# DLRM tower in raw Bass: order of the z split on ScalarE and VectorE within a 512-sample window, and the second layer's semaphore waits on TensorE

A Trainium2 kernel in raw Bass, reviewed for correctness before it was run.

## The reference

~~~python
import numpy as np
import jax
import jax.numpy as jnp
def _softmax(x, axis=-1):
    return jax.nn.softmax(x, axis=axis)
def _gelu(x):
    return jax.nn.gelu(x, approximate=True)
def _silu(x):
    return jax.nn.silu(x)
def _sigmoid(x):
    return jax.nn.sigmoid(x)
def _layernorm(x, axis=-1, eps=1e-05):
    m = jnp.mean(x, axis=axis, keepdims=True)
    v = jnp.var(x, axis=axis, keepdims=True)
    return (x - m) / jnp.sqrt(v + eps)
def _scatter_add(tgt, idx, src, axis=0):
    return tgt.at[idx].add(src)
def _segment_sum(src, seg, n):
    return jax.ops.segment_sum(src, seg, n)
kernel_name = 'mk_dlrm_tower_d1_rec_r8_702ea5'
def setup_inputs(seed: int=0):
    np.random.seed(seed)
    _w = jnp.asarray
    def _rec_inputs():
        import jax
        import jax.numpy as jnp
        _tk = jax.random.key(seed)
        ids = jnp.stack([jax.random.randint(jax.random.fold_in(_tk, 200 + f), (2048,), 0, v, jnp.int32) for f, v in enumerate([1250, 12500, 1250, 125000, 1250, 1250, 1000, 1000, 12500, 1000, 1000, 1000, 1000, 1250, 12500, 1000, 1000, 12500, 12500, 1000, 12500, 1250, 1000, 1250, 1250, 12500])], axis=1)
        tbl_0 = 0.05 * jax.random.normal(jax.random.fold_in(_tk, 500 + 0), (1250, 128), jnp.float32)
        tbl_1 = 0.05 * jax.random.normal(jax.random.fold_in(_tk, 500 + 1), (12500, 128), jnp.float32)
        tbl_2 = 0.05 * jax.random.normal(jax.random.fold_in(_tk, 500 + 2), (1250, 128), jnp.float32)
        tbl_3 = 0.05 * jax.random.normal(jax.random.fold_in(_tk, 500 + 3), (125000, 128), jnp.float32)
        tbl_4 = 0.05 * jax.random.normal(jax.random.fold_in(_tk, 500 + 4), (1250, 128), jnp.float32)
        tbl_5 = 0.05 * jax.random.normal(jax.random.fold_in(_tk, 500 + 5), (1250, 128), jnp.float32)
        tbl_6 = 0.05 * jax.random.normal(jax.random.fold_in(_tk, 500 + 6), (1000, 128), jnp.float32)
        tbl_7 = 0.05 * jax.random.normal(jax.random.fold_in(_tk, 500 + 7), (1000, 128), jnp.float32)
        tbl_8 = 0.05 * jax.random.normal(jax.random.fold_in(_tk, 500 + 8), (12500, 128), jnp.float32)
        tbl_9 = 0.05 * jax.random.normal(jax.random.fold_in(_tk, 500 + 9), (1000, 128), jnp.float32)
        tbl_10 = 0.05 * jax.random.normal(jax.random.fold_in(_tk, 500 + 10), (1000, 128), jnp.float32)
        tbl_11 = 0.05 * jax.random.normal(jax.random.fold_in(_tk, 500 + 11), (1000, 128), jnp.float32)
        tbl_12 = 0.05 * jax.random.normal(jax.random.fold_in(_tk, 500 + 12), (1000, 128), jnp.float32)
        tbl_13 = 0.05 * jax.random.normal(jax.random.fold_in(_tk, 500 + 13), (1250, 128), jnp.float32)
        tbl_14 = 0.05 * jax.random.normal(jax.random.fold_in(_tk, 500 + 14), (12500, 128), jnp.float32)
        tbl_15 = 0.05 * jax.random.normal(jax.random.fold_in(_tk, 500 + 15), (1000, 128), jnp.float32)
        tbl_16 = 0.05 * jax.random.normal(jax.random.fold_in(_tk, 500 + 16), (1000, 128), jnp.float32)
        tbl_17 = 0.05 * jax.random.normal(jax.random.fold_in(_tk, 500 + 17), (12500, 128), jnp.float32)
        tbl_18 = 0.05 * jax.random.normal(jax.random.fold_in(_tk, 500 + 18), (12500, 128), jnp.float32)
        tbl_19 = 0.05 * jax.random.normal(jax.random.fold_in(_tk, 500 + 19), (1000, 128), jnp.float32)
        tbl_20 = 0.05 * jax.random.normal(jax.random.fold_in(_tk, 500 + 20), (12500, 128), jnp.float32)
        tbl_21 = 0.05 * jax.random.normal(jax.random.fold_in(_tk, 500 + 21), (1250, 128), jnp.float32)
        tbl_22 = 0.05 * jax.random.normal(jax.random.fold_in(_tk, 500 + 22), (1000, 128), jnp.float32)
        tbl_23 = 0.05 * jax.random.normal(jax.random.fold_in(_tk, 500 + 23), (1250, 128), jnp.float32)
        tbl_24 = 0.05 * jax.random.normal(jax.random.fold_in(_tk, 500 + 24), (1250, 128), jnp.float32)
        tbl_25 = 0.05 * jax.random.normal(jax.random.fold_in(_tk, 500 + 25), (12500, 128), jnp.float32)
        _rk = jax.random.fold_in(_tk, 7)
        r_dense_x = -0.000514642 + 1.00011 * jax.random.normal(jax.random.fold_in(_rk, 101), (2048, 128), jnp.float32)
        W_top1 = 0.0456912 * jax.random.normal(jax.random.fold_in(_tk, 801), (479, 512), jnp.float32)
        W_top2 = 0.0441942 * jax.random.normal(jax.random.fold_in(_tk, 802), (512, 256), jnp.float32)
        W_top3 = 0.0625 * jax.random.normal(jax.random.fold_in(_tk, 803), (256, 1), jnp.float32)
        b_top1 = jnp.zeros((512,), jnp.float32)
        b_top2 = jnp.zeros((256,), jnp.float32)
        return (r_dense_x, ids, tbl_0, tbl_1, tbl_2, tbl_3, tbl_4, tbl_5, tbl_6, tbl_7, tbl_8, tbl_9, tbl_10, tbl_11, tbl_12, tbl_13, tbl_14, tbl_15, tbl_16, tbl_17, tbl_18, tbl_19, tbl_20, tbl_21, tbl_22, tbl_23, tbl_24, tbl_25, W_top1, b_top1, W_top2, b_top2, W_top3)
    r_dense_x, ids, tbl_0, tbl_1, tbl_2, tbl_3, tbl_4, tbl_5, tbl_6, tbl_7, tbl_8, tbl_9, tbl_10, tbl_11, tbl_12, tbl_13, tbl_14, tbl_15, tbl_16, tbl_17, tbl_18, tbl_19, tbl_20, tbl_21, tbl_22, tbl_23, tbl_24, tbl_25, W_top1, b_top1, W_top2, b_top2, W_top3 = _rec_inputs()
    def _L0_rec_setup():
        import jax, jax.numpy as jnp
        import numpy as np
        F = 26
        D = 128
        B = 2048
        _TRIU_I, _TRIU_J = np.triu_indices(F + 1, k=1)
        _TRIU_I = jnp.asarray(_TRIU_I)
        _TRIU_J = jnp.asarray(_TRIU_J)
        key = jax.random.key(seed)
        k1, k2 = jax.random.split(key)
        sparse_x = jax.random.normal(k1, (B, F, D), dtype=jnp.float32)
        dense_x = jax.random.normal(k2, (B, D), dtype=jnp.float32)
        return {'sparse_x': sparse_x, 'dense_x': dense_x}
    _L0_rec_all = _L0_rec_setup()
    _L0_rec_in = {k: v for k, v in _L0_rec_all.items() if k in ()}
    del _L0_rec_all
    return {'r_dense_x': r_dense_x, 'ids': ids, 'tbl_0': tbl_0, 'tbl_1': tbl_1, 'tbl_2': tbl_2, 'tbl_3': tbl_3, 'tbl_4': tbl_4, 'tbl_5': tbl_5, 'tbl_6': tbl_6, 'tbl_7': tbl_7, 'tbl_8': tbl_8, 'tbl_9': tbl_9, 'tbl_10': tbl_10, 'tbl_11': tbl_11, 'tbl_12': tbl_12, 'tbl_13': tbl_13, 'tbl_14': tbl_14, 'tbl_15': tbl_15, 'tbl_16': tbl_16, 'tbl_17': tbl_17, 'tbl_18': tbl_18, 'tbl_19': tbl_19, 'tbl_20': tbl_20, 'tbl_21': tbl_21, 'tbl_22': tbl_22, 'tbl_23': tbl_23, 'tbl_24': tbl_24, 'tbl_25': tbl_25, 'W_top1': W_top1, 'b_top1': b_top1, 'W_top2': W_top2, 'b_top2': b_top2, 'W_top3': W_top3}
def reference(r_dense_x, ids, tbl_0, tbl_1, tbl_2, tbl_3, tbl_4, tbl_5, tbl_6, tbl_7, tbl_8, tbl_9, tbl_10, tbl_11, tbl_12, tbl_13, tbl_14, tbl_15, tbl_16, tbl_17, tbl_18, tbl_19, tbl_20, tbl_21, tbl_22, tbl_23, tbl_24, tbl_25, W_top1, b_top1, W_top2, b_top2, W_top3):
    import jax
    import jax.numpy as jnp
    def _L0_rec_ref(sparse_x, dense_x):
        import jax, jax.numpy as jnp
        import numpy as np
        F = 26
        D = 128
        B = 2048
        _TRIU_I, _TRIU_J = np.triu_indices(F + 1, k=1)
        _TRIU_I = jnp.asarray(_TRIU_I)
        _TRIU_J = jnp.asarray(_TRIU_J)
        combined = jnp.concatenate([sparse_x, dense_x[:, None, :]], axis=1)
        interact = jnp.einsum('bfd,bgd->bfg', combined, combined)
        return interact[:, _TRIU_I, _TRIU_J]
    e = jnp.stack([tbl_0[ids[:, 0]], tbl_1[ids[:, 1]], tbl_2[ids[:, 2]], tbl_3[ids[:, 3]], tbl_4[ids[:, 4]], tbl_5[ids[:, 5]], tbl_6[ids[:, 6]], tbl_7[ids[:, 7]], tbl_8[ids[:, 8]], tbl_9[ids[:, 9]], tbl_10[ids[:, 10]], tbl_11[ids[:, 11]], tbl_12[ids[:, 12]], tbl_13[ids[:, 13]], tbl_14[ids[:, 14]], tbl_15[ids[:, 15]], tbl_16[ids[:, 16]], tbl_17[ids[:, 17]], tbl_18[ids[:, 18]], tbl_19[ids[:, 19]], tbl_20[ids[:, 20]], tbl_21[ids[:, 21]], tbl_22[ids[:, 22]], tbl_23[ids[:, 23]], tbl_24[ids[:, 24]], tbl_25[ids[:, 25]]], axis=1)
    z = _L0_rec_ref(e, r_dense_x)
    z = z.reshape(z.shape[0], -1)
    h = jnp.concatenate([z, r_dense_x], axis=1)
    h = jnp.maximum(h @ W_top1 + b_top1, 0.0)
    h = jnp.maximum(h @ W_top2 + b_top2, 0.0)
    y = h @ W_top3
    return y
_drawn_inputs = setup_inputs
def setup_inputs(seed=0):
    import zlib
    import numpy as np
    out = dict(_drawn_inputs(seed))
    spreads = {'b_top1': (0.0, 0.1), 'b_top2': (0.0, 0.1)}
    factors = {}
    for name, (base, spread) in spreads.items():
        noise = np.random.default_rng([zlib.crc32(name.encode()), seed]).standard_normal(out[name].shape)
        drawn = base * np.exp(spread * noise) if base else spread * noise
        out[name] = jnp.asarray(drawn.astype(out[name].dtype))
    for name, factor in factors.items():
        out[name] = (out[name] * factor).astype(out[name].dtype)
    return out
~~~

## The kernel before

This version failed with a data race:

~~~text
PsumBankConflict: PSUM bank conflict (core 0): PE WRITE(ps_l0) and the earlier Activation READ(ps_l0) both use PSUM bank 6, partitions 0-31, and nothing orders them: the earlier instruction is Activation instruction #85 and engine PE is only synchronized with Activation instructions through #83. Two engines may not access one 2048-byte PSUM bank within the same 32-partition quadrant at the same time, reads included and whether or not their bytes overlap (here partitions 0-127 on Activation and 0-127 on PE): the bank is one single-ported RAM per partition and the hardware does not arbitrate. On trn2 the NEFF runs to completion and NRT reports TRAINIUM_NC_ERROR_TYPE_PSUM_COLLISION (NRT_EXEC_COMPLETED_WITH_ERR, code 1004), a colliding read can return corrupted data and a colliding Activation or DVE write is mostly dropped; measured for every pairing of a PE write, an Activation read or write and a DVE read or write in one block, clean across quadrants and across banks. Order the two with a semaphore wait, or put them on different banks. (neuron-cc's scheduler fences such pairs, in a pass concourse does not run; Tile serializes the accesses to each PSUM bank.)
Prior Instruction I-1537 : ACT Activation out=[dt.float32r@h1h_set+256:[[1024, 128], [1, 256]]] in=[dt.float32@ps_l0_set+256:[[512, 128], [1, 256]], dt.float32@b1_sb_set+1:[[4, 128], [1, 1]], 1, 0] func=ActivationFunctionType.Relu  update:S[h1_h]++1
[cut]
~~~

~~~python
from contextlib import ExitStack
import concourse.bass as bass
from concourse import mybir
F32 = mybir.dt.float32
F32R = mybir.dt.float32r
I32 = mybir.dt.int32
I16 = mybir.dt.int16
ALU = mybir.AluOpType
ACT = mybir.ActivationFunctionType
B, D, F = 2048, 128, 26
NF = F + 1
H1, H2 = 512, 256
P = 128
TILE = P
STEP = 2 * TILE
TILES, STEPS = B // TILE, B // STEP
N1, N2 = H1 // P, H2 // P
OH_FIELDS = (6, 7, 9, 10, 11, 12, 15, 16, 19, 22)
OH_ROWS = 1000
NOH = len(OH_FIELDS)
KT = -(-OH_ROWS // P)
WIDE = 4 * TILE
WIDES = B // WIDE
BUFS = 4
SLOTS = 5
GATHERED = tuple(f for f in range(F) if f not in OH_FIELDS)
NG = len(GATHERED)
NV = NG + 1
SLOT_OF = (F,) + GATHERED + OH_FIELDS
QF = 4
QUADS = [range(a, min(NV, a + QF)) for a in range(0, NV, QF)]
NQ = len(QUADS)
assert NOH == 2 * SLOTS
S4, SM, HALF_P = 4, 2, 64
GROUPS = TILE // S4
BANKG = 8
GBANKS = GROUPS // BANKG
GCOLS = SM * NF
DQ, DB = 4, 3
LAST_D = DQ * DB + 1
LAST_N = NF // DB
KZ = DQ * NF + LAST_N
ROW_J = NF + LAST_D
Z_DMAS = DQ + DB
TURN_DMAS = 2 * S4
assert NF * (NF - 1) // 2 == NF * LAST_D and LAST_N * DB == NF and KZ <= P
def chunk_rows(k):
    return min(P, OH_ROWS - P * k)
def tower_kernel(nc, x, ids_g, ids_oh, gathered, oh_tables, w1_pairs, w1_dense, w2, w3, b1, b2, out):
    ctx = ExitStack()
    with ctx:
        sb = lambda name, shape, dt=F32: ctx.enter_context(nc.sbuf_tensor(name, shape, dt))
        ps = lambda name, shape: ctx.enter_context(nc.psum_tensor(name, shape, F32))
        sem = lambda name: ctx.enter_context(nc.semaphore(name))
        ident = sb("ident", [P, P])
        row_i = sb("row_i", [P, KT], I32)
        row_of = sb("row_of", [P, KT])
        tab = sb("tab", [P, NOH, 2, KT, D], F32R)
        w1_sb = sb("w1_sb", [P, 2, DB + 1, H1], F32R)
        w2_sb = sb("w2_sb", [P, 2, N1, H2], F32R)
        w3_sb = sb("w3_sb", [P, N2])
        b1_sb = sb("b1_sb", [P, N1])
        b2_sb = sb("b2_sb", [P, N2])
        idx = sb("idx", [P, TILES, NG], I32)
        rows = [sb(f"rows{u}", [P, NV, D]) for u in range(2)]
        ids_b = sb("ids_b", [P, SLOTS, WIDE], I16)
        onehot = [sb(f"onehot{r}", [P, WIDE], F32R) for r in range(BUFS)]
        emb = sb("emb", [P, WIDE, NF])
        gram = sb("gram", [P, SM, NF, GROUPS])
        NSTAGE = 9
        with nc.sbuf_tensor("stage", [P, NSTAGE, 512], F32) as stage:
            pass
        zh = sb("zh", [P, 2, S4, DB, GROUPS], F32R)
        zl = sb("zl", [P, 2, S4, DB, GROUPS], F32R)
        xh = sb("xh", [P, STEP], F32R)
        xl = sb("xl", [P, STEP], F32R)
        h1 = sb("h1", [P, N1 // 2, STEP])
        h1h = sb("h1h", [P, N1, STEP], F32R)
        h1l = sb("h1l", [P, N1, STEP], F32R)
        assert N2 == N1 // 2
        h2 = h1
        y_sb = sb("y_sb", [1, STEP])
        turn = [nc.dram_tensor(f"turn{u}", (S4 * NF, ROW_J * GROUPS), F32) for u in range(2)]
        ps_t = [ps(f"ps_t{i}", [P, QF, TILE]) for i in range(2)]
        ps_g = [ps(f"ps_g{i}", [P, 512]) for i in range(2)]
        ps_o = [ps(f"ps_o{i}", [P, WIDE]) for i in range(2)]
        ps_l = [ps(f"ps_l{i}", [P, 2, STEP]) for i in range(2)]
        consts_made = sem("consts_made")
        small_in = sem("small_in")
        idx_in = [sem(f"idx_in{i}") for i in range(2)]
        ids_in = [sem(f"ids_in{o}") for o in range(SLOTS)]
        x_in = [sem(f"x_in{u}") for u in range(2)]
        rows_in = [[sem(f"rows_in{u}_{k}") for k in range(NQ)] for u in range(2)]
        chunk_in = [sem(f"chunk_in{r}") for r in range(NSTAGE)]
        chunk_h = sem("chunk_h")
        chunk_l = sem("chunk_l")
        gram_zeroed = sem("gram_zeroed")
        onehot_made = sem("onehot_made")
        onehot_used = sem("onehot_used")
        unit_kept = sem("unit_kept")
        quad_turned = sem("quad_turned")
        quad_kept = sem("quad_kept")
        gram_done = sem("gram_done")
        gram_kept = [sem(f"gram_kept{h}") for h in range(2)]
        turn_out = [sem(f"turn_out{u}") for u in range(2)]
        z_in = [sem(f"z_in{u}") for u in range(2)]
        z_h = sem("z_h")
        z_l = sem("z_l")
        x_h = sem("x_h")
        x_l = sem("x_l")
        w1_done = sem("w1_done")
        w1_last = sem("w1_last")
        h1_h = sem("h1_h")
        h1_l = sem("h1_l")
        w2_done = sem("w2_done")
        h2_made = sem("h2_made")
        w3_done = sem("w3_done")
        y_made = sem("y_made")
        y_out = sem("y_out")
        block = ctx.enter_context(nc.Block())
        f32 = lambda ap: ap.bitcast(F32)
        x_t = x.rearrange("(t p) d -> t p d", p=TILE)
        chunks = []
        for n in range(NOH):
            for ks in (range(0, KT // 2), range(KT // 2, KT)):
                chunks.append((n, ks))
        TAB_CHUNKS = len(chunks)
        chunks += [("w1", b) for b in range(DB + 1)] + [("w2", a) for a in range(2)]
        NCHUNKS = len(chunks)
        LOADS = [sum(1 for k in ks if chunk_rows(k) < P) + 1 if n not in ("w1", "w2") else 1 for n, ks in chunks]
        def stage_of(c):
            return stage[:, c % NSTAGE, :]
        def chunk_count(c):
            return 16 * sum(LOADS[b] for b in range(c + 1) if b % NSTAGE == c % NSTAGE)
        def chunk_parts(c):
            n, ks = chunks[c]
            at = stage_of(c)
            if n == "w1":
                kz = P if ks == DB else KZ
                src = w1_dense if ks == DB else w1_pairs[:, ks, :]
                return [(src, at[0:kz, :], w1_sb[0:kz, 0, ks, :], w1_sb[0:kz, 1, ks, :])]
            if n == "w2":
                cs = slice(ks * N1 // 2, (ks + 1) * N1 // 2)
                at = at.rearrange("p (c n) -> p c n", n=H2)
                return [(w2[:, cs, :], at, w2_sb[:, 0, cs, :], w2_sb[:, 1, cs, :])]
            full = [k for k in ks if chunk_rows(k) == P]
            at = at.rearrange("p (k d) -> p k d", d=D)
            a, b = full[0], full[-1] + 1
            pieces = [(oh_tables[n][P * a:P * b, :].rearrange("(k p) d -> p k d", p=P), at[:, 0:b - a, :],
                       tab[:, n, 0, a:b, :], tab[:, n, 1, a:b, :])]
            for k in ks:
                r = chunk_rows(k)
                if r < P:
                    pieces.append((oh_tables[n][P * k:P * k + r, :], at[0:r, k - a, :],
                                   tab[0:r, n, 0, k, :], tab[0:r, n, 1, k, :]))
            return pieces
        def unit_at(w, o):
            return w * NOH + o
        def fill_at(w, o, k):
            return (w * NOH + o) * KT + k
        def quad_at(tile, k):
            return tile * NQ + k
        def at_tile(tile):
            return TILE * (tile % (WIDE // TILE))
        def x_of(t):
            at = at_tile(2 * t)
            return emb[:, at:at + STEP, :].rearrange("p (u g s) f -> p u s g f", u=2, s=S4)[:, :, :, :, 0]
        def by_strip(ap):
            return ap.rearrange("p (u s g) -> p u s g", s=S4, g=GROUPS)
        def strip_at(s):
            return HALF_P * (s // SM) + NF * (s % SM), s % SM
        def strip_out(u, s):
            p, c = strip_at(s)
            to = turn[u].ap().rearrange("(s i) n -> s i n", s=S4)
            own = gram[p:p + NF, c].rearrange("p j g -> p (j g)")
            return [(own, to[s, :, 0:NF * GROUPS]), (own[:, 0:LAST_D * GROUPS], to[s, :, NF * GROUPS:])]
        def z_back(u):
            row = ROW_J * GROUPS
            to = f32(zl[:, u]).rearrange("p s d g -> p s (d g)")
            return [(bass.AP(turn[u], (DB * q + 1) * GROUPS, [[row + GROUPS, NF], [NF * row, S4], [1, DB * GROUPS]]),
                     to[NF * q:NF * (q + 1), :, :]) for q in range(DQ)] + [
                    (bass.AP(turn[u], LAST_D * GROUPS + LAST_N * blk * (row + GROUPS),
                             [[row + GROUPS, LAST_N], [NF * row, S4], [1, GROUPS]]),
                     f32(zl[DQ * NF:KZ, u, :, blk, :])) for blk in range(DB)]
        def last_bank(n):
            return (ps_o[0][:], ps_o[1][:], ps_t[0][:, 0:2, :].rearrange("p a b -> p (a b)"),
                    ps_t[1][:, 0:2, :].rearrange("p a b -> p (a b)"))[n][:, 0:STEP]
        def gram_of(h):
            return gram[0:P].rearrange("p s j g -> p (s j) g")[:, :, BANKG * h:BANKG * (h + 1)]
        def products_of(h):
            return ps_g[h % 2][0:P, 0:BANKG * GCOLS].rearrange("p (g c) -> p c g", c=GCOLS)
        @block.gpsimd
        def _(pool):
            nc.gpsimd.memset(ident[:], 0.0).then_inc(consts_made, 1)
            nc.gpsimd.iota(row_i[:], pattern=[[P, KT]], base=0, channel_multiplier=1).then_inc(consts_made, 1)
            pool.wait_ge(consts_made, 2)
            nc.gpsimd.affine_select(out=ident[:], in_=ident[:], compare_op=ALU.not_equal, fill=1.0, base=0,
                                    pattern=[[-1, P]], channel_multiplier=1).then_inc(consts_made, 1)
            def gather(tile):
                u = tile % 2
                if tile < 2:
                    pool.wait_ge(idx_in[tile], 16)
                for k, slots in enumerate(QUADS):
                    if tile >= 2:
                        pool.wait_ge(quad_turned, quad_at(tile - 2, k) + 1)
                    for v in slots:
                        if SLOT_OF[v] == F:
                            continue
                        nc.gpsimd.indirect_dma_start(
                            out=rows[u][:, v, :], out_offset=None, in_=gathered[GATHERED.index(SLOT_OF[v])],
                            in_offset=bass.IndirectOffsetOnAxis(ap=idx[:, tile, v - 1:v], axis=0),
                        ).then_inc(rows_in[u][k], 16)
            for tile in range(TILES):
                gather(tile)
        @block.sync
        def _(sp):
            def load_x(tile):
                u = tile % 2
                if tile >= 2:
                    sp.wait_ge(quad_turned, quad_at(tile - 2, 0) + 1)
                sp.dma_start(rows[u][:, 0, :], x_t[tile]).then_inc(x_in[u], 16)
            def load_ids(w, o):
                n = unit_at(w, o)
                if n >= SLOTS:
                    sp.wait_ge(onehot_made, KT * (n - SLOTS + 1))
                sp.dma_start(ids_b[:, n % SLOTS, :], ids_oh[o, WIDE * w:WIDE * (w + 1)].partition_broadcast(P)
                             ).then_inc(ids_in[n % SLOTS], 16)
            def load_chunk(c):
                if c >= NSTAGE:
                    sp.wait_ge(chunk_l, c - NSTAGE + 1)
                for src, at, _, _ in chunk_parts(c):
                    sp.dma_start(at, src).then_inc(chunk_in[c % NSTAGE], 16)
            def spread(tile):
                u = tile % 2
                for h in range(2):
                    sp.wait_ge(gram_kept[h], GBANKS // 2 * (tile + 1))
                if tile >= 2:
                    sp.wait_ge(z_in[u], Z_DMAS * 16 * (tile // 2))
                for s in range(S4 // 2 if tile == TILES - 1 else S4):
                    for src, to in strip_out(u, s):
                        sp.dma_start(to, src).then_inc(turn_out[u], 16)
            def fetch_z(tile):
                u = tile % 2
                t = tile // 2
                if t:
                    sp.wait_ge(w1_done, 2 * t)
                else:
                    sp.wait_ge(chunk_l, NCHUNKS)
                sp.wait_ge(turn_out[u], TURN_DMAS * 16 * (tile // 2 + 1))
                for src, to in z_back(u)[:DQ] if tile == TILES - 1 else z_back(u):
                    sp.dma_start(to, src).then_inc(z_in[u], 16)
            def store_y(t):
                sp.wait_ge(y_made, t + 1)
                sp.dma_start(out.rearrange("b o -> o b")[:, STEP * t:STEP * (t + 1)], y_sb[:]).then_inc(y_out, 16)
            sp.dma_start(idx[:, 0, :], ids_g[:, 0, :]).then_inc(idx_in[0], 16)
            for c in range(4):
                load_chunk(c)
            sp.dma_start(idx[:, 1:, :], ids_g[:, 1:, :]).then_inc(idx_in[1], 16)
            load_x(0)
            for c in range(4, NCHUNKS):
                load_chunk(c)
                if c == 10:
                    load_x(1)
                if c >= 12 and c % 2 == 0 and c < 12 + 2 * SLOTS:
                    load_ids(0, SLOTS + (c - 12) // 2)
            load_x(2)
            load_x(3)
            spread(0)
            fetch_z(0)
            spread(1)
            fetch_z(1)
            for o in range(SLOTS):
                load_ids(1, o)
            load_x(4)
            spread(2)
            load_x(5)
            fetch_z(2)
            for w in range(1, WIDES):
                a = 4 * w
                spread(a - 1)
                load_ids(w, SLOTS)
                fetch_z(a - 1)
                load_ids(w, SLOTS + 1)
                load_x(a + 2)
                store_y(2 * w - 2)
                load_ids(w, SLOTS + 2)
                load_ids(w, SLOTS + 3)
                load_x(a + 3)
                load_ids(w, SLOTS + 4)
                spread(a)
                fetch_z(a)
                spread(a + 1)
                fetch_z(a + 1)
                store_y(2 * w - 1)
                if w + 1 < WIDES:
                    for o in range(SLOTS):
                        load_ids(w + 1, o)
                    load_x(a + 4)
                spread(a + 2)
                if w + 1 < WIDES:
                    load_x(a + 5)
                fetch_z(a + 2)
            spread(TILES - 1)
            fetch_z(TILES - 1)
            store_y(STEPS - 2)
            store_y(STEPS - 1)
            sp.wait_ge(y_out, 16 * STEPS)
        @block.scalar
        def _(act):
            def chunk(c):
                act.wait_ge(chunk_in[c % NSTAGE], chunk_count(c))
                for _, at, hi, _ in chunk_parts(c):
                    last = nc.scalar.copy(hi, at)
                last.then_inc(chunk_h, 1)
            def keep_unit(w, o):
                n = unit_at(w, o)
                act.wait_ge(onehot_used, KT * (n + 1))
                nc.scalar.copy(emb[:, :, NV + o], ps_o[n % 2][:]).then_inc(unit_kept, 1)
            def keep_quad(tile, k):
                m = quad_at(tile, k)
                a, b = QUADS[k][0], QUADS[k][-1] + 1
                cols = slice(at_tile(tile), at_tile(tile) + TILE)
                act.wait_ge(quad_turned, m + 1)
                nc.scalar.copy(emb[:, cols, a:b], ps_t[m % 2][:, 0:b - a, :].rearrange("p f b -> p b f")
                               ).then_inc(quad_kept, 1)
            def keep_gram(tile):
                if tile:
                    act.wait_ge(turn_out[(tile - 1) % 2], TURN_DMAS * 16 * ((tile + 1) // 2))
                for h in range(1, GBANKS, 2):
                    act.wait_ge(gram_done, GBANKS * tile + h + 1)
                    nc.scalar.copy(gram_of(h), products_of(h)).then_inc(gram_kept[h % 2], 1)
            def split_z(t, u):
                act.wait_ge(z_in[u], Z_DMAS * 16 * (t + 1))
                nc.scalar.copy(zh[0:KZ, u], f32(zl[0:KZ, u])).then_inc(z_h, 1)
            def split_x(t):
                act.wait_ge(quad_kept, quad_at(2 * t + 1, 0) + 1)
                nc.scalar.copy(by_strip(xh[:]), x_of(t)).then_inc(x_h, 1)
            def layer1(t, bank):
                act.wait_ge(w1_done, 2 * t + bank + 1)
                if t and bank == 0:
                    act.wait_ge(w3_done, t)
                if 2 * t + bank:
                    act.wait_ge(h1_l, 4 * t + 2 * bank)
                for i in range(2):
                    n = 2 * bank + i
                    nc.scalar.activation(h1[:, i, :], ps_l[bank][:, i, :], ACT.Relu, bias=b1_sb[:, n:n + 1])
                    nc.scalar.activation(h1h[:, n, :], ps_l[bank][:, i, :], ACT.Relu, bias=b1_sb[:, n:n + 1]
                                         ).then_inc(h1_h, 1)
            def last_layer1(n):
                act.wait_ge(w1_last, n + 1)
                act.wait_ge(w3_done, STEPS - 1)
                act.wait_ge(h1_l, 4 * (STEPS - 1) + max(0, n - 1))
                nc.scalar.activation(h1[:, n % 2, :], last_bank(n), ACT.Relu, bias=b1_sb[:, n:n + 1])
                nc.scalar.activation(h1h[:, n, :], last_bank(n), ACT.Relu, bias=b1_sb[:, n:n + 1]
                                     ).then_inc(h1_h, 1)
            def layer2(t):
                act.wait_ge(w2_done, t + 1)
                if t:
                    act.wait_ge(w3_done, t)
                for n in range(N2):
                    last = nc.scalar.activation(h2[:, n, :], ps_l[0][:, n, :], ACT.Relu, bias=b2_sb[:, n:n + 1])
                last.then_inc(h2_made, 1)
            for o in range(SLOTS):
                act.dma_start(ids_b[:, o, :], ids_oh[o, 0:WIDE].partition_broadcast(P)).then_inc(ids_in[o], 16)
            for dst, src in ((b1_sb, b1), (b2_sb, b2), (w3_sb, w3)):
                act.dma_start(dst[:], src).then_inc(small_in, 16)
            act.wait_ge(consts_made, 2)
            nc.scalar.copy(row_of[:], row_i[:]).then_inc(consts_made, 1)
            act.wait_ge(small_in, 48)
            def chunks_to(a, b):
                for c in range(a, b):
                    chunk(c)
            def first_half(w):
                a, b = 4 * w, 4 * w + 1
                keep_unit(w, 0)
                keep_unit(w, 1)
                keep_quad(a, 0)
                keep_unit(w, 2)
                keep_quad(a, 1)
                keep_unit(w, 3)
                split_z(2 * w - 1, 1)
                keep_quad(a, 2)
                keep_unit(w, 4)
                keep_quad(a, 3)
                keep_unit(w, 5)
                keep_quad(a, 4)
                keep_unit(w, 6)
                keep_quad(b, 0)
                keep_unit(w, 7)
                keep_quad(b, 1)
                keep_unit(w, 8)
                keep_quad(b, 2)
                keep_unit(w, 9)
                keep_gram(a)
                keep_quad(b, 3)
                keep_quad(b, 4)
                layer1(2 * w - 1, 0)
                layer1(2 * w - 1, 1)
                split_x(2 * w)
                keep_gram(b)
                layer2(2 * w - 1)
            chunks_to(0, 6)
            keep_unit(0, 0)
            keep_quad(0, 0)
            chunks_to(6, 8)
            keep_unit(0, 1)
            keep_quad(0, 1)
            chunks_to(8, 10)
            keep_unit(0, 2)
            keep_quad(0, 2)
            chunks_to(10, 12)
            keep_unit(0, 3)
            keep_quad(0, 3)
            keep_quad(0, 4)
            chunks_to(12, 14)
            keep_unit(0, 4)
            chunks_to(14, 16)
            keep_unit(0, 5)
            keep_quad(1, 0)
            chunks_to(16, 18)
            keep_unit(0, 6)
            keep_quad(1, 1)
            chunks_to(18, 20)
            keep_unit(0, 7)
            keep_quad(1, 2)
            chunks_to(20, 23)
            keep_unit(0, 8)
            keep_quad(1, 3)
            chunks_to(23, NCHUNKS)
            keep_unit(0, 9)
            keep_quad(1, 4)
            act.wait_ge(chunk_l, NCHUNKS)
            split_x(0)
            keep_gram(0)
            keep_quad(2, 0)
            keep_quad(2, 1)
            keep_gram(1)
            keep_quad(2, 2)
            split_z(0, 0)
            keep_quad(2, 3)
            keep_quad(2, 4)
            keep_gram(2)
            keep_quad(3, 0)
            keep_quad(3, 1)
            split_z(0, 1)
            layer1(0, 0)
            keep_quad(3, 2)
            layer1(0, 1)
            split_x(1)
            keep_quad(3, 3)
            layer2(0)
            split_z(1, 0)
            keep_quad(3, 4)
            keep_gram(3)
            for w in range(1, WIDES - 1):
                first_half(w)
                c, d = 4 * w + 2, 4 * w + 3
                keep_quad(c, 0)
                split_z(2 * w, 0)
                for k in range(1, NQ):
                    keep_quad(c, k)
                keep_gram(c)
                keep_quad(d, 0)
                split_z(2 * w, 1)
                layer1(2 * w, 0)
                keep_quad(d, 1)
                layer1(2 * w, 1)
                split_x(2 * w + 1)
                keep_quad(d, 2)
                keep_quad(d, 3)
                layer2(2 * w)
                split_z(2 * w + 1, 0)
                keep_quad(d, 4)
                keep_gram(d)
            first_half(WIDES - 1)
            t, a, b = STEPS - 1, TILES - 2, TILES - 1
            keep_quad(a, 0)
            split_z(t - 1, 0)
            for k in range(1, NQ):
                keep_quad(a, k)
            keep_gram(a)
            keep_quad(b, 0)
            keep_quad(b, 1)
            split_z(t - 1, 1)
            layer1(t - 1, 0)
            keep_quad(b, 2)
            layer1(t - 1, 1)
            split_x(t)
            keep_quad(b, 3)
            keep_quad(b, 4)
            split_z(t, 0)
            keep_gram(b)
            for h in range(2):
                act.wait_ge(gram_kept[h], GBANKS // 2 * TILES)
            act.wait_ge(z_in[1], Z_DMAS * 16 * (STEPS - 1))
            for s in range(S4 // 2, S4):
                for src, to in strip_out(1, s):
                    act.dma_start(to, src).then_inc(turn_out[1], 16)
            layer2(t - 1)
            act.wait_ge(w1_done, 2 * t)
            act.wait_ge(turn_out[1], TURN_DMAS * 16 * STEPS)
            for src, to in z_back(1)[DQ:]:
                act.dma_start(to, src).then_inc(z_in[1], 16)
            split_z(t, 1)
            for n in range(N1):
                last_layer1(n)
            layer2(t)
        @block.vector
        def _(dve):
            def chunk(c):
                dve.wait_ge(chunk_h, c + 1)
                for _, at, hi, lo in chunk_parts(c):
                    last = nc.vector.tensor_tensor(lo, at, f32(hi), ALU.subtract)
                last.then_inc(chunk_l, 1)
            def make(w, o, k):
                n = fill_at(w, o, k)
                u = unit_at(w, o)
                if k == 0:
                    dve.wait_ge(ids_in[u % SLOTS], 16 * (u // SLOTS + 1))
                if n >= BUFS:
                    dve.wait_ge(onehot_used, n - BUFS + 1)
                r = chunk_rows(k)
                nc.vector.tensor_scalar(onehot[n % BUFS][0:r, :], ids_b[0:r, u % SLOTS, :], row_of[0:r, k:k + 1],
                                        None, ALU.is_equal).then_inc(onehot_made, 1)
            def makes(w, first, end):
                for n in range(first, end):
                    make(w, n // KT, n % KT)
            def keep_gram(tile):
                if tile:
                    dve.wait_ge(turn_out[(tile - 1) % 2], TURN_DMAS * 16 * ((tile + 1) // 2))
                for h in range(0, GBANKS, 2):
                    dve.wait_ge(gram_done, GBANKS * tile + h + 1)
                    nc.vector.tensor_copy(gram_of(h), products_of(h)).then_inc(gram_kept[h % 2], 1)
            def split_z(t, u):
                dve.wait_ge(z_h, 2 * t + u + 1)
                nc.vector.tensor_tensor(zl[0:KZ, u], f32(zl[0:KZ, u]), f32(zh[0:KZ, u]), ALU.subtract
                                        ).then_inc(z_l, 1)
            def split_x(t):
                dve.wait_ge(x_h, t + 1)
                nc.vector.tensor_tensor(by_strip(xl[:]), x_of(t), by_strip(f32(xh[:])), ALU.subtract).then_inc(x_l, 1)
            def layer1(t, bank):
                for i in range(2):
                    n = 2 * bank + i
                    dve.wait_ge(h1_h, 4 * t + n + 1)
                    nc.vector.tensor_tensor(h1l[:, n, :], h1[:, i, :], f32(h1h[:, n, :]), ALU.subtract).then_inc(h1_l, 1)
            def keep_y(t):
                dve.wait_ge(w3_done, t + 1)
                if t:
                    dve.wait_ge(y_out, 16 * t)
                nc.vector.tensor_copy(y_sb[:].rearrange("p (u g s) -> p u s g", g=GROUPS, s=S4),
                                      by_strip(ps_l[1][0:1, 0, :])).then_inc(y_made, 1)
            for i in range(2):
                nc.vector.memset(ps_g[i][:], 0.0).then_inc(gram_zeroed, 1)
            dve.wait_ge(consts_made, 4)
            ALL = NOH * KT
            makes(0, 0, BUFS)
            chunk(0)
            chunk(1)
            for c in range(2, TAB_CHUNKS):
                chunk(c)
                makes(0, KT // 2 * (c - 1), KT // 2 * c)
            makes(0, ALL - BUFS, ALL)
            for c in range(TAB_CHUNKS, NCHUNKS):
                chunk(c)
            split_x(0)
            keep_gram(0)
            keep_gram(1)
            split_z(0, 0)
            keep_gram(2)
            split_z(0, 1)
            layer1(0, 0)
            layer1(0, 1)
            split_x(1)
            split_z(1, 0)
            makes(1, 0, BUFS)
            keep_gram(3)
            for w in range(1, WIDES):
                a = 4 * w
                makes(w, BUFS, 2 * BUFS)
                keep_y(2 * w - 2)
                makes(w, 2 * BUFS, 5 * BUFS)
                split_z(2 * w - 1, 1)
                makes(w, 5 * BUFS, ALL)
                keep_gram(a)
                layer1(2 * w - 1, 0)
                layer1(2 * w - 1, 1)
                split_x(2 * w)
                keep_gram(a + 1)
                split_z(2 * w, 0)
                keep_y(2 * w - 1)
                keep_gram(a + 2)
                split_z(2 * w, 1)
                layer1(2 * w, 0)
                layer1(2 * w, 1)
                split_x(2 * w + 1)
                split_z(2 * w + 1, 0)
                if w + 1 < WIDES:
                    makes(w + 1, 0, BUFS)
                keep_gram(a + 3)
            t = STEPS - 1
            keep_y(t - 1)
            split_z(t, 1)
            layer1(t, 0)
            layer1(t, 1)
            keep_y(t)
        @block.tensor
        def _(pe):
            def unit(w, o):
                n = unit_at(w, o)
                if n >= 2:
                    pe.wait_ge(unit_kept, n - 1)
                if w == 0:
                    pe.wait_ge(chunk_l, 2 * (o + 1))
                for k in range(KT):
                    m = fill_at(w, o, k)
                    r = chunk_rows(k)
                    pe.wait_ge(onehot_made, m + 1)
                    for part in range(2):
                        last = nc.tensor.matmul(ps_o[n % 2][:], tab[0:r, o, part, k, :], onehot[m % BUFS][0:r, :],
                                                start=(k, part) == (0, 0), stop=(k, part) == (KT - 1, 1))
                    last.then_inc(onehot_used, 1)
            def quad(tile, k):
                u, m = tile % 2, quad_at(tile, k)
                if m >= 2:
                    pe.wait_ge(quad_kept, m - 1)
                if k == 0:
                    pe.wait_ge(x_in[u], 16 * (tile // 2 + 1))
                n = sum(1 for v in QUADS[k] if SLOT_OF[v] != F)
                pe.wait_ge(rows_in[u][k], 16 * n * (tile // 2 + 1))
                for i, v in enumerate(QUADS[k]):
                    last = nc.tensor.transpose(ps_t[m % 2][:, i, :], rows[u][:, v, :], ident[:])
                last.then_inc(quad_turned, 1)
            def products(tile):
                pe.wait_ge(quad_kept, quad_at(tile, NQ - 1) + 1)
                pe.wait_ge(unit_kept, unit_at(tile // 4, NOH - 1) + 1)
                for h in range(GBANKS):
                    if tile or h >= 2:
                        pe.wait_ge(gram_kept[h % 2], (GBANKS * tile + h) // 2)
                    for g in range(BANKG):
                        b = at_tile(tile) + S4 * (BANKG * h + g)
                        for q in range(S4 // SM):
                            v = emb[:, b + SM * q:b + SM * (q + 1), :].rearrange("p b f -> p (b f)")
                            last = nc.tensor.matmul(ps_g[h % 2][HALF_P * q:HALF_P * q + GCOLS, GCOLS * g:GCOLS * (g + 1)],
                                                    v, v, start=True, stop=True)
                    last.then_inc(gram_done, 1)
            def w1_part(n, wp, blk):
                return w1_sb[0:P if blk == DB else KZ, wp, blk, P * n:P * (n + 1)]
            def z_part(vp, blk, a, b):
                if blk == DB:
                    return (xh, xl)[vp][:, TILE * a:TILE * b]
                return (zh, zl)[vp][0:KZ, a:b, :, blk, :].rearrange("p u s g -> p (u s) g")
            PRODUCTS = ((0, 0), (0, 1), (1, 0))
            def layer1(t, bank):
                if bank == 0:
                    pe.wait_ge(z_l, 2 * t + 2)
                    pe.wait_ge(x_l, t + 1)
                    if t:
                        pe.wait_ge(h2_made, t)
                elif t:
                    pe.wait_ge(y_made, t)
                for i in range(2):
                    n = 0
                    for wp, vp in PRODUCTS:
                        for blk in range(DB + 1):
                            last = nc.tensor.matmul(ps_l[bank][:, i, :], w1_part(2 * bank + i, wp, blk), z_part(vp, blk, 0, 2),
                                                    start=n == 0, stop=n == 3 * (DB + 1) - 1)
                            n += 1
                last.then_inc(w1_done, 1)
            def last_layer1():
                t = STEPS - 1
                pe.wait_ge(x_l, t + 1)
                for n in range(N1):
                    for wp, vp in PRODUCTS:
                        nc.tensor.matmul(last_bank(n), w1_part(n, wp, DB), z_part(vp, DB, 0, 2),
                                         start=(wp, vp) == (0, 0), stop=False, skip_group_check=True)
                pe.wait_ge(z_l, 2 * t + 1)
                for n in range(N1):
                    for wp, vp in PRODUCTS:
                        for blk in range(DB):
                            nc.tensor.matmul(last_bank(n)[:, 0:TILE], w1_part(n, wp, blk), z_part(vp, blk, 0, 1),
                                             start=False, stop=False, skip_group_check=True)
                pe.wait_ge(z_l, 2 * t + 2)
                for n in range(N1):
                    for wp, vp in PRODUCTS:
                        for blk in range(DB):
                            last = nc.tensor.matmul(last_bank(n)[:, TILE:STEP], w1_part(n, wp, blk),
                                                    z_part(vp, blk, 1, 2), start=False,
                                                    stop=(wp, blk) == (1, DB - 1), skip_group_check=True)
                    last.then_inc(w1_last, 1)
            def layer2(t):
                if t == STEPS - 1:
                    pe.wait_ge(h2_made, t)
                for c in range(N1):
                    pe.wait_ge(h1_l, 4 * t + c + 1)
                    for n in range(N2):
                        for i, (wp, v) in enumerate(((0, h1h), (0, h1l), (1, h1h))):
                            last = nc.tensor.matmul(ps_l[0][:, n, :], w2_sb[:, wp, c, P * n:P * (n + 1)], v[:, c, :],
                                                    start=(c, n, i) == (0, 0, 0), stop=(c, n, i) == (N1 - 1, N2 - 1, 2),
                                                    skip_group_check=True)
                last.then_inc(w2_done, 1)
            def layer3(t):
                pe.wait_ge(h2_made, t + 1)
                if t == STEPS - 1:
                    pe.wait_ge(y_made, t)
                for n in range(N2):
                    last = nc.tensor.matmul(ps_l[1][0:1, 0, :], w3_sb[:, n:n + 1], h2[:, n, :],
                                            start=n == 0, stop=n == N2 - 1)
                last.then_inc(w3_done, 1)
            pe.wait_ge(consts_made, 4)
            pe.wait_ge(gram_zeroed, 2)
            pe.wait_ge(small_in, 48)
            def first_half(w):
                a, b = 4 * w, 4 * w + 1
                unit(w, 0)
                unit(w, 1)
                quad(a, 0)
                unit(w, 2)
                quad(a, 1)
                unit(w, 3)
                quad(a, 2)
                unit(w, 4)
                quad(a, 3)
                unit(w, 5)
                quad(a, 4)
                unit(w, 6)
                quad(b, 0)
                unit(w, 7)
                quad(b, 1)
                unit(w, 8)
                quad(b, 2)
                unit(w, 9)
                products(a)
                quad(b, 3)
                quad(b, 4)
                layer1(2 * w - 1, 0)
                layer1(2 * w - 1, 1)
                products(b)
                layer2(2 * w - 1)
            unit(0, 0)
            quad(0, 0)
            unit(0, 1)
            quad(0, 1)
            unit(0, 2)
            quad(0, 2)
            unit(0, 3)
            quad(0, 3)
            quad(0, 4)
            unit(0, 4)
            unit(0, 5)
            quad(1, 0)
            unit(0, 6)
            quad(1, 1)
            unit(0, 7)
            quad(1, 2)
            unit(0, 8)
            quad(1, 3)
            unit(0, 9)
            quad(1, 4)
            products(0)
            quad(2, 0)
            quad(2, 1)
            products(1)
            quad(2, 2)
            quad(2, 3)
            quad(2, 4)
            products(2)
            quad(3, 0)
            quad(3, 1)
            pe.wait_ge(chunk_l, NCHUNKS)
            layer1(0, 0)
            quad(3, 2)
            layer1(0, 1)
            quad(3, 3)
            layer2(0)
            quad(3, 4)
            products(3)
            layer3(0)
            for w in range(1, WIDES - 1):
                first_half(w)
                c, d = 4 * w + 2, 4 * w + 3
                quad(c, 0)
                layer3(2 * w - 1)
                for k in range(1, NQ):
                    quad(c, k)
                products(c)
                quad(d, 0)
                layer1(2 * w, 0)
                quad(d, 1)
                layer1(2 * w, 1)
                quad(d, 2)
                quad(d, 3)
                layer2(2 * w)
                quad(d, 4)
                products(d)
                layer3(2 * w)
            first_half(WIDES - 1)
            t, a, b = STEPS - 1, TILES - 2, TILES - 1
            quad(a, 0)
            layer3(t - 2)
            for k in range(1, NQ):
                quad(a, k)
            products(a)
            quad(b, 0)
            quad(b, 1)
            layer1(t - 1, 0)
            quad(b, 2)
            layer1(t - 1, 1)
            quad(b, 3)
            quad(b, 4)
            products(b)
            layer2(t - 1)
            layer3(t - 1)
            last_layer1()
            layer2(t)
            layer3(t)
def kernel(**inputs):
    import numpy as np
    import concourse.bacc as bacc
    from concourse.bass_utils import run_bass_kernel_spmd
    arrays = {name: np.ascontiguousarray(a) for name, a in inputs.items()}
    ids = arrays.pop("ids")
    assert ids.dtype == np.int32 and max(OH_ROWS, 1) < 1 << 15
    arrays["ids_oh"] = np.ascontiguousarray(ids.view(np.int16).reshape(B, F, 2)[:, list(OH_FIELDS), 0].T)
    arrays["ids_g"] = np.ascontiguousarray(ids[:, list(GATHERED)].reshape(TILES, P, NG).transpose(1, 0, 2))
    w1 = arrays.pop("W_top1")
    pairs = NF * (NF - 1) // 2
    row = np.zeros((NF, NF), np.int64)
    a, b = np.triu_indices(NF, k=1)
    row[a, b] = row[b, a] = np.arange(pairs)
    vec = np.array(SLOT_OF)
    laid = np.zeros((KZ, DB, H1), w1.dtype)
    for blk in range(DB):
        for q in range(DQ):
            i = np.arange(NF)
            laid[q * NF + i, blk] = w1[row[vec[i], vec[(i + DB * q + blk + 1) % NF]]]
        i = LAST_N * blk + np.arange(LAST_N)
        laid[DQ * NF:, blk] = w1[row[vec[i], vec[(i + LAST_D) % NF]]]
    arrays["w1_pairs"] = laid
    arrays["w1_dense"] = np.ascontiguousarray(w1[pairs:])
    arrays["w2"] = np.ascontiguousarray(arrays.pop("W_top2").reshape(N1, P, H2).transpose(1, 0, 2))
    arrays["w3"] = np.ascontiguousarray(arrays.pop("W_top3").reshape(N2, P).T)
    arrays["b1"] = np.ascontiguousarray(arrays.pop("b_top1").reshape(N1, P).T)
    arrays["b2"] = np.ascontiguousarray(arrays.pop("b_top2").reshape(N2, P).T)
    nc = bacc.Bacc("TRN2", target_bir_lowering=False, num_devices=1, dynamic_dma_scratch_size=8192)
    ap = {name: nc.dram_tensor(name, a.shape, mybir.dt.from_np(a.dtype), kind="ExternalInput").ap()
          for name, a in arrays.items()}
    out = nc.dram_tensor("y", (B, 1), F32, kind="ExternalOutput").ap()
    tower_kernel(nc, ap["r_dense_x"], ap["ids_g"], ap["ids_oh"], [ap[f"tbl_{f}"] for f in GATHERED],
                 [ap[f"tbl_{f}"] for f in OH_FIELDS], ap["w1_pairs"], ap["w1_dense"],
                 ap["w2"], ap["w3"], ap["b1"], ap["b2"], out)
    return run_bass_kernel_spmd(nc, [arrays], core_ids=[0]).results[0]["y"]
~~~

## The change

The kernel computes the whole recommendation tower on one core. Embeddings come from gathers and one-hot matmuls, pairwise products go through DRAM to be laid out for the first layer, and the first two dense layers use high/low float32r splits, all hand-synchronised across five engines. This revision makes the second layer's matmuls wait until both halves of `ps_l[0]` have been evacuated before that bank is written again. It also moves the high and low halves of `split_z(2 * w - 1, 1)` to matching points in the ScalarE and VectorE streams, so that one-hot production for the window keeps flowing around them.

~~~diff
--- before.py
+++ after.py
@@ -376,10 +376,10 @@
                 keep_unit(w, 1)
                 keep_quad(a, 0)
                 keep_unit(w, 2)
                 keep_quad(a, 1)
+                split_z(2 * w - 1, 1)
                 keep_unit(w, 3)
-                split_z(2 * w - 1, 1)
                 keep_quad(a, 2)
                 keep_unit(w, 4)
                 keep_quad(a, 3)
                 keep_unit(w, 5)
@@ -577,11 +577,11 @@
             for w in range(1, WIDES):
                 a = 4 * w
                 makes(w, BUFS, 2 * BUFS)
                 keep_y(2 * w - 2)
-                makes(w, 2 * BUFS, 5 * BUFS)
+                makes(w, 2 * BUFS, 7 * BUFS)
                 split_z(2 * w - 1, 1)
-                makes(w, 5 * BUFS, ALL)
+                makes(w, 7 * BUFS, ALL)
                 keep_gram(a)
                 layer1(2 * w - 1, 0)
                 layer1(2 * w - 1, 1)
                 split_x(2 * w)
@@ -690,9 +690,9 @@
             def layer2(t):
                 if t == STEPS - 1:
                     pe.wait_ge(h2_made, t)
                 for c in range(N1):
-                    pe.wait_ge(h1_l, 4 * t + c + 1)
+                    pe.wait_ge(h1_l, 4 * t + (c + 1 if t == STEPS - 1 else max(c + 1, 2)))
                     for n in range(N2):
                         for i, (wp, v) in enumerate(((0, h1h), (0, h1l), (1, h1h))):
                             last = nc.tensor.matmul(ps_l[0][:, n, :], w2_sb[:, wp, c, P * n:P * (n + 1)], v[:, c, :],
                                                     start=(c, n, i) == (0, 0, 0), stop=(c, n, i) == (N1 - 1, N2 - 1, 2),
~~~

## The check

The check is the build for the chip, then a run in the instruction-level simulator with its race detector on. The run must end, and the outputs must be finite and agree with the reference within bounds. The ways it can end:

A. it passes
B. a data race: two accesses to the same memory (SBUF, PSUM or DRAM) that nothing orders, a PSUM bank conflict among them
C. a semaphore race: a wait that different increments can meet, or an increment or clear that is not ordered with a wait and can change what the wait sees
D. deadlock or hang: instructions wait on each other for ever, whether the build finds the cycle, the simulator stops, or the run times out
E. NaN or inf turns up in an output or on the way
F. wrong values: finite, but they differ from the reference by more than the check allows
G. a read of memory that was never written or still holds another tile's data, or an access out of bounds
H. the build refuses the kernel: no space, an operand or instruction that the hardware rules do not allow, or a check of the builder such as low-precision accumulation
I. the chip stops the program with an error

## The review, before the run

**PSUM bank `ps_l[0]` (the reported conflict).** ScalarE's `layer1(t, 0)` reads it four times, and the last read is the `h1h` activation for n=1. PE's `layer2(t)` then writes the bank with `start` at c=0.
- The new wait is `4 * t + max(c + 1, 2)`. The second `h1_l` increment comes after VectorE waited `h1_h >= 4t+2`, so all four reads are complete.
- At t=7 the wait stays `c + 1`. There layer 1 lives in `last_bank(n)` (`ps_o`, `ps_t`), and `ps_l[0]` is covered by `pe.wait_ge(h2_made, t)`.
- `layer1(t+1, 0)` waits `h2_made`, which covers ScalarE's `layer2` reads.

**`ps_l[1]`.** `layer3(t)` waits `h2_made >= t+1`, which follows ScalarE's bank-1 reads in queue order. `layer1(t, 1)` and the last `layer3` wait `y_made`, covering `keep_y`. Safe.

**Other banks.**
- `ps_t`, `ps_o` and `ps_g` are guarded by `quad_kept`, `unit_kept` and `gram_kept`.
- Before `last_layer1`, `products(15)` has waited `quad_kept >= 80` and `unit_kept >= 40`, so the reused banks are empty.

**Least trusted place: the moved `split_z(2w-1, 1)`, as a possible deadlock.**
- VectorE makes fills 0..27, then waits `z_h >= 4w`.
- ScalarE first needs `keep_unit(w,2)`, which needs fills up to 23, and `keep_quad(a,1)`, which PE issues right after `unit(w,2)`. Both are reachable with 28 fills.
- ScalarE then waits `z_in[1] >= 112*2w`. SP's `fetch_z(a-1)` sits behind `load_ids(w, SLOTS)`, which needs `onehot_made >= 80w+8`, and behind `w1_done >= 4w-2`. Both are already met.
- `keep_unit(w,3)` needs fills up to 31 and now follows the ScalarE split, so VectorE is released first. In the old order VectorE stopped at fill 20 while ScalarE still needed fill 31, a cycle that is now gone.
- PE can run to `unit(w,4)` and `quad(a,3)` meanwhile. `unit(w,5)` needs `keep_unit(w,3)`, which follows.

**Rest of the window.**
- SP's `load_x(a+3)` needs only `quad(b,0)`, so ids for unit 9 arrive before fill 72.
- `products(b)` at h=2 needs VectorE `keep_gram(b)`. That follows `split_x(2w)`, which ScalarE performs before its own `keep_gram(b)`.
- `layer1(2w,1)` needs `keep_y(2w-1)`, which needs `layer3(2w-1)`, earlier on PE.
- In the tail, ScalarE's strip DMAs precede both engines' `turn_out[1] >= 1024` wait. `z_in[1]` reaches 896 with four loads from SP and three from ScalarE. No cycle found.

**`zl`/`zh` reuse.** `fetch_z` waits `w1_done >= 2t`, so PE has finished with both before the DMA lands. ScalarE's write of `zh` follows that DMA through `z_in`. Moving the split earlier does not weaken this.

**`h1` aliased with `h2`.**
- ScalarE's `layer2` writes after `w2_done`, which implies `h1_l >= 4t+4`.
- `layer1` waits `w3_done >= t`, and bank 1 waits `h1_l >= 4t+2`. The last step waits `28 + max(0, n-1)`, enough for the two-slot reuse.

**`h1h`, `h1l`, `xh`, `xl`.** Each rewrite is behind `w2_done` or `w1_done`, directly or through `h1_h`/`x_h`.

**`emb`.** Rewrites follow PE units or quads issued after the previous window's `products`. VectorE's x reads are ordered through `x_l` and `w1_done`. Concurrent ScalarE writes touch other fields of `emb`.

**`gram`, `turn`.** `turn_out` and `z_in` are waited at full multiples of 128 and 112, never at partial counts.

**Layout and numerics.** Distances 1..12 plus 13 cover 351 pairs and match `laid`. `keep_y` undoes the (u s g) order. `start` flags clear each bank once per group. Three-term float32r products leave a second-order error. Unused `ps_g` rows are memset. The `stage` alias is exactly 18432 bytes and guarded by `chunk_l >= NCHUNKS`.

Chances: A 84, B 5, C 2, D 4, E 0.5, F 3, G 0.5, H 0.5, I 0.5.

Forecast: A

## The result

The version passed the check.

## Why

**Bank `ps_l[0]`.** The earlier run decides this place. The prior instruction it names writes `h1h_set+256`, reads `ps_l0_set+256` and takes bias `b1_sb_set+1`, so it is the n=1 `h1h` activation of `layer1`.
- Counting ScalarE's stream puts it at step 0. There are 8 DMAs, 1 `row_of` copy, 36 chunk copies, 10 units, 17 quads, 6 gram copies, 1 x split and 2 z splits, 81 in all. If DMAs count, waits do not, and numbering starts at 1, `layer1(0, 0)` is #82 to #85.
- The old `4 * t + c + 1` at c=0 was met once VectorE had waited for the first `h1h`, #83. That is the number in the message, and it leaves #84 and #85 unordered.
- The new `max(c + 1, 2)` needs the second `h1_l`. VectorE gives it after `dve.wait_ge(h1_h, 4 * t + n + 1)` with n=1, so #85 is done.
- At the last step the wait stays `c + 1`. Layer 1 then reads `last_bank(n)`, and `pe.wait_ge(h2_made, t)` covers the earlier `layer2` reads of `ps_l[0]`.

**The z split across two engines.** In code order, VectorE makes fills 0..27 of the window and then waits for `z_h >= 4w`. ScalarE runs `keep_unit(w, 2)`, `keep_quad(a, 1)`, the split, and then `keep_unit(w, 3)`.
- With KT = 8, `keep_unit(w, 2)` needs fills up to 23. All are made before VectorE stops, so ScalarE reaches its split.
- That split also waits on `z_in[1]`. `fetch_z(a - 1)` feeds it after `load_ids(w, SLOTS)`, which needs only 8 fills of the window, and after `w1_done >= 4w - 2`, met by the previous window.

Both halves of the move are needed, by count; neither variant alone was run.
- With VectorE left at 20 fills, ScalarE would wait in `keep_unit(w, 2)` for fill 23. VectorE would already be at its split, ahead of that fill, waiting for ScalarE.
- With ScalarE's split left after `keep_unit(w, 3)`, it would need fill 31 while VectorE had stopped after 28.
- By the same count, the previous version (20 fills, split after `keep_unit(w, 3)`) held this cycle too. The race was reported first, and `layer2(0)` comes before the window loop, so no run shows that hang.

**Other reuse.** The diff leaves these guards alone, and the pass agrees with them.
- `fetch_z` waits `w1_done >= 2t` before it overwrites `zl`. ScalarE rewrites `zh` only after that DMA.
- `layer1` on PE waits `h2_made` for bank 0 and `y_made` for bank 1.
- `turn_out` and `z_in` are waited on only at complete totals.

The evidence does not settle how large the numerical margin is, or whether the new order is faster.

## On a chip

The simulator's race detector models the PSUM bank conflict that the tool message describes as a trn2 error, and this version cleared it in simulation only. How silicon rounds the float32r high parts, and so how much accuracy the three-product scheme keeps there, rests on nothing shown.

## The review in hindsight

The forecast was right. Two steps decided it. One was tying the second `h1_l` increment to "all four reads are complete" in `ps_l[0]`. The other was counting fills: "`keep_unit(w,2)`, which needs fills up to 23" against the 28 that VectorE has made. The review also saw that the old order of 20 fills against fill 31 was a cycle, which the earlier run never reached.

One side remark overstates, if its "meanwhile" means the time in which ScalarE's split waits. "PE can run to `unit(w,4)` and `quad(a,3)` meanwhile" counts only ScalarE's releases. While ScalarE is still waiting on `z_in`, VectorE has stopped after fill 27, so PE gets only through the first half of `unit(w, 3)`, which needs fills 24 to 31. The line `makes(w, 2 * BUFS, 7 * BUFS)` ahead of VectorE's split shows it. The conclusion is unaffected, because ScalarE's split needs nothing from PE beyond `unit(w, 2)` and `quad(a, 1)`.

## What to carry to other kernels

When a reader signals once per part of a PSUM bank, the next writer of that bank in the same quadrants must wait for the signal of the last part, or for one that follows it, even if its first matmul needs only the first part's data. The Trainium skill's page "PSUM — Partial Sum Buffer" says to guard by bank and quadrant, not by address, and the earlier run failed exactly there. When the two halves of a handshake move in two engine streams, recount what each stream has produced before its wait against what the other needs to reach its signal.
